# A change to a kernel

A Trainium2 kernel in Tile for eight cores. Each change is traced through the code before it is run; then its result is given, and at the end why.

## The inputs

From the reference program:

~~~python
kernel_name = 'mk_sandwich_d2_jaxref_r4_a6207f'
~~~

The reference program's inputs, by name, type and shape, before any split over the cores:

~~~text
L0_attn_x: bfloat16 [2, 1024, 512]
L0_attn_Wq: bfloat16 [512, 512]
L0_attn_bq: bfloat16 [512]
L0_attn_Wkv: bfloat16 [512, 128]
L0_attn_bkv: bfloat16 [128]
L0_ffn_w1: bfloat16 [1408, 512]
L0_ffn_w2: bfloat16 [1408, 512]
L0_ffn_w3: bfloat16 [512, 1408]
L1_attn_q_w: bfloat16 [512, 512]
L1_attn_kv_w: bfloat16 [256, 512]
L1_attn_c_w: bfloat16 [512, 512]
L1_ffn_w_gate: bfloat16 [512, 2048]
L1_ffn_w_up: bfloat16 [512, 2048]
L1_ffn_w_down: bfloat16 [2048, 512]
~~~

## The kernel

This version passes the check below.

~~~python
import numpy as np
import ml_dtypes
from concourse import mybir
import concourse.bass as bass
BF = mybir.dt.bfloat16
F32 = mybir.dt.float32
I32 = mybir.dt.int32
ACT = mybir.ActivationFunctionType
ALU = mybir.AluOpType
AX = mybir.AxisListType
ALL8 = ("core_a", "core_b", "hbm")
GROUPS = [list(range(8))]
D = 512
NH0 = 1408
HS = NH0 // 8
NI = 2048
EPS = 1e-5
PIECES = ((0, 2), (2, 6), (6, 11))
def input_shard_spec():
    return {
        "L0_ffn_w1": (ALL8, None),
        "L0_ffn_w2": (ALL8, None),
        "L0_ffn_w3": (None, ALL8),
    }
def _tables():
    inv = 1.0 / (10000.0 ** (2.0 * np.arange(16, dtype=np.float32) / 32.0))
    rope = np.zeros((8, 128, 2, 256), np.float32)
    offs = np.zeros((8, 16), np.int32)
    msk = np.zeros((8, 128, 40), np.float32)
    d = np.arange(128) % 32 // 2
    for c in range(8):
        b, j = c // 4, 3 - c % 4
        pos = np.concatenate([np.arange(128) + 128 * j, np.arange(128) + 128 * (7 - j)]).astype(np.float32)
        ang = pos[None, :] * inv[d][:, None].astype(np.float32)
        rope[c, :, 0] = np.cos(ang)
        rope[c, :, 1] = np.sin(ang)
        for t in range(3):
            if j > t:
                core, half, qo = 4 * b + 3 - t, 0, 0
            else:
                core, half, qo = 4 * b + t - j, 1, 128
            offs[c, t] = core * 512 + half * 256
            offs[c, 8 + t] = qo
            msk[c, :, t] = 1.0 if j > t else 0.0
            msk[c, :, 4 + t] = 0.0 if j > t else 1.0
        offs[c, 12] = 4 * b
        for a in range(2):
            own = (j, 7 - j)[a]
            for i in range(8):
                kb = (3 - i % 4, 4 + i % 4)[i // 4]
                msk[c, :, 8 + 16 * a + 2 * i] = 1.0 if kb < own else 0.0
                msk[c, :, 9 + 16 * a + 2 * i] = 1.0 if kb == own else 0.0
    ident = np.eye(128, dtype=np.float32)
    tri = (np.arange(128)[:, None] <= np.arange(128)[None, :]).astype(np.float32)
    i = np.arange(32)
    sel = np.broadcast_to((i[None, None, :] % 4 == np.arange(4)[None, :, None]), (128, 4, 32)).reshape(128, 128)
    p = np.arange(128)
    spread = np.stack([(p[:, None] // 32 == p[None, :] // 32) & (p[:, None] % 32 == r) for r in range(4)], 1).reshape(128, 512)
    bf = ml_dtypes.bfloat16
    cst = np.concatenate([ident, tri, sel.astype(np.float32), spread.astype(np.float32), tri.T, (p[:, None] // 32 == np.arange(4)[None, :]).astype(np.float32)], 1)
    return rope.reshape(8, 128, 512).astype(bf), offs, msk, cst.astype(bf)
def kernel(tc, ins, outs):
    nc = tc.nc
    x, out = ins["L0_attn_x"], outs[0]
    rope_np, offs_np, msk_np, cst_np = _tables()
    rope_d = nc.inline_tensor(rope_np, name="ropetab")
    offs_d = nc.inline_tensor(offs_np, name="offstab")
    msk_d = nc.inline_tensor(msk_np, name="msktab")
    cst_d = nc.inline_tensor(cst_np, name="csttab")
    def after(inst, prereq):
        tc.add_manual_dep(inst.ins, prereq.ins.name,
                          mybir.DependencyInfo(mybir.DependencyClass.Sync, mybir.DependencyReason.DATA), reason="order")
    with tc.sbuf_pool(name="sb", bufs=1) as sb, tc.sbuf_pool(name="wk", bufs=2) as wk, \
         tc.psum_pool(name="pbig", bufs=2) as pbig, tc.psum_pool(name="pacc", bufs=2) as pacc:
        turn = [0]
        def acc(shape, dt=F32):
            turn[0] ^= 1
            return pacc.tile(shape, dt, name="acc" if turn[0] else "bcc")
        nc.scalar.preload_act_table_set("natural_log_exp_and_others")
        kvg = sb.tile([128, 8, 512], BF, name="kvg")
        ofull = [sb.tile([128, 8, n], BF, name=f"ofull{t}") for t, n in ((0, D), (1, D // 2), (2, D // 2))]
        gnorm = sb.tile([1, 8, 1], F32, name="gnorm")
        f0_cm = tc.sbuf_pool(name="f0", bufs=1)
        f0 = f0_cm.__enter__()
        e0_cm = tc.sbuf_pool(name="e0", bufs=1, side="right")
        e0 = e0_cm.__enter__()
        gall = f0.tile([8, 4], F32, name="gall")
        w12g = [f0.tile([128, 8, 8, 16 * (j1 - j0)], BF, name=f"w12g{i}") for i, (j0, j1) in enumerate(PIECES)]
        w3ga = f0.tile([128, 8, D], BF, name="w3ga")
        w3gb = f0.tile([128, 3, D], BF, name="w3gb")
        def bcast(cc, i, dst, src, pat, full, **sizes):
            inc = cc.remote_dma_broadcast_einops(dst, src, remote_sem=cc.sems[i], repeat=pat, sizes=sizes or None)
            cc.wait_inc(cc.sems[i], inc, acquire=[full])
        with tc.collective(replica_groups=GROUPS, shared_outs=[t[:] for t in (gall, *w12g, w3ga, w3gb)], sems=6) as cc:
            w1s = e0.tile([88, 2, D], BF, name="w1s")
            w2s = e0.tile([88, 2, D], BF, name="w2s")
            w3s = e0.tile([128, 4, HS], BF, name="w3s")
            nc.sync.dma_start(out=w1s[:], in_=ins["L0_ffn_w1"].rearrange("(s p) d -> p s d", p=88))
            nc.sync.dma_start(out=w2s[:], in_=ins["L0_ffn_w2"].rearrange("(s p) d -> p s d", p=88))
            nc.sync.dma_start(out=w3s[:], in_=ins["L0_ffn_w3"].rearrange("(o p) h -> p o h", p=128))
            pid = nc.sync.partition_id()
            b_ = pid // 4
            j_ = pid % 4
            xa = sb.tile([128, 2, D], BF, name="xa")
            nc.sync.dma_start(out=xa[:, 0, :], in_=x[bass.ds(b_, 1), bass.ds(384 - j_ * 128, 128), :].rearrange("a p d -> (a p) d"))
            nc.sync.dma_start(out=xa[:, 1, :], in_=x[bass.ds(b_, 1), bass.ds(512 + j_ * 128, 128), :].rearrange("a p d -> (a p) d"))
            cst = sb.tile([128, 1028], BF, name="cst")
            nc.sync.dma_start(out=cst[:], in_=cst_d[:, :])
            ident, tri, sel, spread, low, grp = cst[:, 0:128], cst[:, 128:256], cst[:, 256:384], cst[:, 384:896], cst[:, 896:1024], cst[:, 1024:1028]
            wkv = sb.tile([128, 4, 128], BF, name="wkv")
            nc.sync.dma_start(out=wkv[:], in_=ins["L0_attn_Wkv"].rearrange("(k p) c -> p k c", p=128))
            bkv = sb.tile([1, 128], BF, name="bkv")
            nc.sync.dma_start(out=bkv[:], in_=ins["L0_attn_bkv"][:].unsqueeze(0))
            ones_f = sb.tile([128, 128], F32, name="ones_f")
            nc.vector.memset(ones_f[:], 1.0)
            ones_b = sb.tile([128, 128], BF, name="ones_b")
            nc.vector.memset(ones_b[:], 1.0)
            nhalf = sb.tile([128, 1], F32, name="nhalf")
            nc.vector.memset(nhalf[:], -0.5)
            epst = sb.tile([128, 1], F32, name="epst")
            nc.vector.memset(epst[:], EPS)
            wu_ps = pbig.tile([128, 2, 512], F32, name="big")
            warm = sb.tile([128, 512], BF, name="warm")
            nc.vector.memset(warm[:], 0.0)
            for _ in range(8):
                nc.tensor.matmul(wu_ps[:, 0], lhsT=warm[:, 0:128], rhs=warm[:], start=True, stop=True)
            last = {}
            def switch_tables(name):
                last["table"] = nc.scalar.preload_act_table_set(name)
                after(last["table"], last["act"])
            def ln_coef(src, eps=EPS, on_act=False):
                st = wk.tile([128, 6], F32, name="st", bufs=4)
                mv = wk.tile([128, 2], F32, name="mv", bufs=8)
                ve = wk.tile([128, 1], F32, name="ve", bufs=4)
                rs = wk.tile([128, 1], F32, name="rs", bufs=8)
                nc.vector.bn_stats(st[:], src)
                nc.vector.bn_aggr(mv[:], st[:])
                if on_act:
                    nc.scalar.activation(out=ve[:], in_=mv[:, 1:2], func=ACT.Ln, bias=epst[:], scale=1.0)
                    last["act"] = nc.scalar.activation(out=rs[:], in_=ve[:], func=ACT.Exp, scale=-0.5)
                else:
                    nc.vector.tensor_scalar(out=ve[:], in0=mv[:, 1:2], scalar1=eps, scalar2=None, op0=ALU.add)
                    nc.gpsimd.tensor_tensor(out=rs[:], in0=ve[:], in1=nhalf[:], op=ALU.pow)
                return mv[:, 0:1], rs[:]
            def norm(dst, src, coef):
                nc.vector.tensor_scalar(out=dst, in0=src, scalar1=coef[0], scalar2=coef[1], op0=ALU.subtract, op1=ALU.mult)
            def transpose_to(dst, src, eng="v", nm=None):
                pt = pacc.tile([128, 4, 128], BF, name=nm) if nm else acc([128, 4, 128], BF)
                for k in range(4):
                    last["tp"] = nc.tensor.transpose(out=pt[:, k, :], in_=src[:, k * 128:(k + 1) * 128], identity=ident)
                if eng == "v":
                    nc.vector.tensor_copy(dst, pt[:])
                else:
                    last["act"] = nc.scalar.copy(out=dst, in_=pt[:])
            def add_ln(y, xprev, xnew, eps, on_act=True):
                m, rs = ln_coef(y, eps)
                xs = wk.tile([128, D], F32, name="xs")
                nc.vector.scalar_tensor_tensor(out=xs[:], in0=y, scalar=rs, in1=xprev, op0=ALU.mult, op1=ALU.add)
                xn = wk.tile([128, D], BF, name="xn")
                norm(xn[:], xs[:], ln_coef(xs[:]))
                c = wk.tile([128, 1], F32, name="c")
                nc.vector.scalar_tensor_tensor(out=c[:], in0=m, scalar=-1.0, in1=rs, op0=ALU.mult, op1=ALU.mult)
                if on_act:
                    nc.scalar.activation(out=xnew, in_=xs[:], func=ACT.Identity, bias=c[:], scale=1.0)
                else:
                    nc.vector.tensor_scalar(out=xnew, in0=xs[:], scalar1=c[:], scalar2=None, op0=ALU.add)
                return xn
            ps = sb.tile([128, 3], F32, name="ps")
            nc.vector.memset(ps[:], 0.0)
            junk = e0.tile([128, 2, D], BF, name="junk")
            nc.scalar.activation(out=junk[0:88], in_=w1s[:], func=ACT.Abs, accum_out=ps[0:88, 0:1])
            nc.vector.tensor_reduce(out=ps[0:88, 1:2], in_=w2s[:], axis=AX.XY, op=ALU.add, apply_absolute_value=True)
            nc.scalar.activation(out=junk[:].rearrange("p a b -> p (a b)")[:, 0:4 * HS], in_=w3s[:].rearrange("p o h -> p (o h)"), func=ACT.Abs, accum_out=ps[:, 2:3])
            gp = acc([1, 4])
            nc.tensor.matmul(gp[:, 0:3], lhsT=ones_f[:, 0:1], rhs=ps[:], start=True, stop=True)
            gs = sb.tile([1, 4], F32, name="gs")
            nc.scalar.copy(out=gs[:, 0:3], in_=gp[:, 0:3])
            bcast(cc, 0, gall[:, 0:3], gs[:, 0:3], "R p f -> S (R p) f", gall[:])
            scale_sent = cc.last_trigger
            qws = f0.tile([128, 4, D], BF, name="qws")
            after(nc.sync.dma_start(out=qws[:], in_=ins["L1_attn_q_w"].rearrange("(o p) d -> p o d", p=128)), scale_sent)
            kvws = f0.tile([128, 2, D], BF, name="kvws")
            after(nc.sync.dma_start(out=kvws[:], in_=ins["L1_attn_kv_w"].rearrange("(o p) d -> p o d", p=128)), scale_sent)
            msk = sb.tile([128, 40], F32, name="msk")
            after(nc.sync.dma_start(out=msk[:], in_=msk_d[bass.ds(pid, 1), :, :].rearrange("a p f -> (a p) f")), scale_sent)
            rope = sb.tile([128, 2, 256], BF, name="rope")
            after(nc.sync.dma_start(out=rope[:], in_=rope_d[bass.ds(pid, 1), :, :].rearrange("a p (s f) -> (a p) s f", s=2)), scale_sent)
            x1 = sb.tile([128, 2, D], F32, name="x1")
            xn1T = sb.tile([128, 4, 256], BF, name="xn1T")
            wv = wkv[:].rearrange("p k (g two d) -> p k g two d", g=4, two=2)
            bv = bkv[:].rearrange("o (g two d) -> o g two d", g=4, two=2)
            xns = [wk.tile([128, D], BF, name="xn") for t in range(2)]
            for t in range(2):
                norm(xns[t][:], xa[:, t, :], ln_coef(xa[:, t, :], on_act=True))
            w12r = e0.tile([128, 2, 4, HS], BF, name="w12r")
            pw = pbig.tile([128, 2, 512], F32, name="big")
            pwv = pw[:].bitcast(BF)
            for wi, ws in ((0, w1s), (1, w2s)):
                for k in range(4):
                    for s in range(2):
                        nc.tensor.transpose(out=pwv[:, wi, k * HS + s * 88:k * HS + (s + 1) * 88], in_=ws[:, s, k * 128:(k + 1) * 128], identity=ident[0:88, 0:88])
                nc.scalar.copy(out=w12r[:, wi].rearrange("p k h -> p (k h)"), in_=pwv[:, wi, 0:4 * HS])
            thp = pw[:, 0, 500:504]
            nc.tensor.matmul(thp[:, 0:3], lhsT=ones_f[0:8, :], rhs=gall[:, 0:3], start=True, stop=True)
            th = sb.tile([128, 3], F32, name="th")
            nth = sb.tile([128, 3], F32, name="nth")
            n_el = float(NH0 * D)
            nc.vector.tensor_scalar(out=th[:], in0=thp[:, 0:3], scalar1=0.5 / n_el, scalar2=0.5e-8, op0=ALU.mult, op1=ALU.add)
            nc.vector.tensor_scalar(out=nth[:], in0=thp[:, 0:3], scalar1=-0.5 / n_el, scalar2=-0.5e-8, op0=ALU.mult, op1=ALU.add)
            vps = []
            for t in range(2):
                xnT = wk.tile([128, 4, 128], BF, name="xnT")
                transpose_to(xnT[:], xns[t][:])
                vp = acc([128, 64])
                for k in range(4):
                    nc.tensor.matmul(vp[:], lhsT=xnT[:, k, :], rhs=wv[:, k, :, 1, :], start=(k == 0), stop=False)
                nc.tensor.matmul(vp[:], lhsT=ones_b[0:1, :], rhs=bv[:, :, 1, :], start=False, stop=True)
                vps.append(vp)
            w3ra = e0.tile([128, D], BF, name="w3ra")
            w3rb = e0.tile([48, D], BF, name="w3rb")
            pw = pbig.tile([128, 2, 512], F32, name="big")
            pwv = pw[:].bitcast(BF)
            for o in range(4):
                nc.tensor.transpose(out=pwv[:, 0, o * 128:(o + 1) * 128], in_=w3s[:, o, 0:128], identity=ident)
                nc.tensor.transpose(out=pwv[0:48, 1, o * 128:(o + 1) * 128], in_=w3s[:, o, 128:HS], identity=ident)
            nc.scalar.copy(out=w3ra[:], in_=pwv[:, 0, 0:512])
            nc.scalar.copy(out=w3rb[:], in_=pwv[0:48, 1, 0:512])
            def ternary(dst, src, wi, tmp):
                p = src.shape[0]
                nc.vector.tensor_scalar(out=tmp, in0=src, scalar1=nth[0:p, wi:wi + 1], scalar2=None, op0=ALU.is_lt)
                nc.vector.tensor_scalar(out=dst, in0=src, scalar1=th[0:p, wi:wi + 1], scalar2=None, op0=ALU.is_gt)
                nc.vector.tensor_tensor(out=dst, in0=dst, in1=tmp, op=ALU.subtract)
            jpairs = [(0, 1), (2, 3), (4, 5), (6, 7), (8, 9), (10,)]
            def gather(js):
                i = next(i for i, p in enumerate(PIECES) if p[0] <= js[0] < p[1])
                res = []
                for j in js:
                    jj = j - PIECES[i][0]
                    wj = f0.tile([128, 8, 8, 16], BF, name="wj", bufs=5)
                    nc.vector.tensor_copy(wj[:].rearrange("p w r q -> p r w q"), w12g[i][:, :, :, jj * 16:(jj + 1) * 16])
                    res.append(wj)
                return res
            def send_piece(i):
                j0, j1 = PIECES[i]
                n = 16 * (j1 - j0)
                q = e0.tile([128, 2, 4, n], BF, name=f"w12q{i}")
                tmp = e0.tile([128, 2, 4, n], BF, name=f"w12t{i}")
                for wi in range(2):
                    ternary(q[:, wi], w12r[:, wi, :, j0 * 16:j1 * 16], wi, tmp[:, wi])
                bcast(cc, 1 + i, w12g[i][:].rearrange("p r w f -> p r (w f)"), q[:].rearrange("p w k f -> p (w k f)"), "R p f -> S p R f", w12g[i][:])
            send_piece(0)
            filler = acc([128, 512])
            for _ in range(15):
                nc.tensor.matmul(filler[:], lhsT=warm[:, 0:128], rhs=warm[:], start=True, stop=True)
            for t in range(2):
                vn = wk.tile([128, 4, 1, 16], F32, name="vn")
                norm(vn[:].rearrange("p g o d -> p (g o d)"), vps[t][:], ln_coef(vps[t][:], on_act=True))
                nc.vector.tensor_tensor(out=x1[:, t, :].rearrange("p (g h d) -> p g h d", g=4, h=8),
                                        in0=xa[:, t, :].rearrange("p (g h d) -> p g h d", g=4, h=8),
                                        in1=vn[:].to_broadcast([128, 4, 8, 16]), op=ALU.add)
            for t in range(2):
                xn = wk.tile([128, D], BF, name="xn")
                m, rs = ln_coef(x1[:, t, :], on_act=True)
                nb = wk.tile([128, 1], F32, name="nb")
                nc.vector.scalar_tensor_tensor(out=nb[:], in0=m, scalar=-1.0, in1=rs, op0=ALU.mult, op1=ALU.mult)
                last["act"] = nc.scalar.activation(out=xn[:], in_=x1[:, t, :], func=ACT.Identity, bias=nb[:], scale=rs)
                transpose_to(xn1T[:, :, t * 128:(t + 1) * 128], xn[:], "s")
                if t == 0:
                    filler = acc([128, 4, 128])
                    for _ in range(6):
                        nc.tensor.matmul(filler[:], lhsT=warm[:, 0:128], rhs=xn1T[:, :, 0:128], start=True, stop=True)
            send_piece(1)
            wj0 = gather(jpairs[0])
            send_piece(2)
            w3qa = e0.tile([128, D], BF, name="w3qa")
            w3qb = e0.tile([48, D], BF, name="w3qb")
            w3ta = e0.tile([128, D], BF, name="w3ta")
            w3tb = e0.tile([48, D], BF, name="w3tb")
            ternary(w3qa[:], w3ra[:], 2, w3ta[:])
            ternary(w3qb[:], w3rb[:], 2, w3tb[:])
            bcast(cc, 4, w3ga[:], w3qa[:], "R (j q) o -> S (R q) j o", w3ga[:], j=8, q=16)
            bcast(cc, 5, w3gb[:], w3qb[:], "R (j q) o -> S (R q) j o", w3gb[:], j=3, q=16)
            w3_sent = cc.last_trigger
        with tc.collective(replica_groups=GROUPS, shared_outs=[t[:] for t in (kvg, gnorm, *ofull)], sems=5) as cc:
            qwT = sb.tile([128, 4, D], BF, name="qwT")
            qwR = sb.tile([128, 4, D], BF, name="qwR")
            kvT = sb.tile([128, 4, 256], BF, name="kvT")
            kwR = sb.tile([128, 4, 128], BF, name="kwR")
            cwT = sb.tile([128, 4, D], BF, name="cwT")
            def rotated(dst, src):
                d2 = dst.rearrange("p k (c two) -> p k c two", two=2)
                s2 = src.rearrange("p k (c two) -> p k c two", two=2)
                nc.scalar.mul(out=d2[:, :, :, 0], in_=s2[:, :, :, 1], mul=-1.0)
                nc.scalar.copy(out=d2[:, :, :, 1], in_=s2[:, :, :, 0])
            def prep_kv(k):
                pt = acc([128, 2, 128], BF)
                for o in range(2):
                    nc.tensor.transpose(out=pt[:, o, :], in_=kvws[:, o, k * 128:(k + 1) * 128], identity=ident)
                nc.scalar.copy(out=kvT[:, k, :], in_=pt[:].rearrange("p o c -> p (o c)"))
            def prep_q(k):
                pt = acc([128, 4, 128], BF)
                for o in range(4):
                    nc.tensor.transpose(out=pt[:, o, :], in_=qws[:, o, k * 128:(k + 1) * 128], identity=ident)
                nc.scalar.copy(out=qwT[:, k, :].rearrange("p (r g d) -> p g r d", g=4, r=4), in_=pt[:].rearrange("p g (r d) -> p g r d", r=4))
            def prep_c(r):
                pt = acc([128, 4, 128], BF)
                for o in range(4):
                    nc.tensor.transpose(out=pt[:, o, :], in_=cwp[:, o, r * 128:(r + 1) * 128], identity=ident)
                nc.scalar.copy(out=cwT[:, r, :], in_=pt[:].rearrange("p o c -> p (o c)"))
            prep = [lambda k=k: (prep_kv(k), prep_q(k)) for k in range(4)]
            e0_cm.__exit__(None, None, None)
            f1_cm = tc.sbuf_pool(name="f1", bufs=1, side="right", reuse_waits="tile")
            f1 = f1_cm.__enter__()
            offs = sb.tile([1, 16], I32, name="offs")
            after(nc.sync.dma_start(out=offs[:], in_=offs_d[bass.ds(pid, 1), :]), w3_sent)
            wg = f1.tile([128, 4, NI], BF, name="wg")
            wu = f1.tile([128, 4, NI], BF, name="wu")
            wd = f1.tile([128, 4, 4, D], BF, name="wd")
            cws, cwp = wd[:, 3], wd[:, 2]
            after(nc.sync.dma_start(out=cws, in_=ins["L1_attn_c_w"].rearrange("(o p) d -> p o d", p=128)), w3_sent)
            for k in range(4):
                after(nc.sync.dma_start(out=wg[:, k], in_=ins["L1_ffn_w_gate"][k * 128:(k + 1) * 128, :]), w3_sent)
                after(nc.sync.dma_start(out=wu[:, k], in_=ins["L1_ffn_w_up"][k * 128:(k + 1) * 128, :]), w3_sent)
            switch_tables("exp_and_others")
            hd = f0.tile([128, 11, 256], BF, name="hd")
            def hidden(js, wjs):
                pgu = pbig.tile([128, 2, 2, 256], F32, name="big")
                for jn in range(len(js)):
                    for wi in range(2):
                        for k in range(4):
                            nc.tensor.matmul(pgu[:, jn, wi, :], lhsT=wjs[jn][:, wi * 4 + k].rearrange("p r q -> p (r q)"), rhs=xn1T[:, k, :], start=(k == 0), stop=(k == 3))
                return pgu
            with tc.manual_schedule(engines={mybir.EngineType.PE, mybir.EngineType.Activation, mybir.EngineType.DVE}):
                wjs = [wj0, gather(jpairs[1])]
                pgu = hidden(jpairs[0], wjs.pop(0))
                for n, js in enumerate(jpairs):
                    m = len(js)
                    sg = f0.tile([128, 2, 256], F32, name="sg", bufs=2)
                    after(nc.scalar.activation(out=sg[:, 0:m], in_=pgu[:, 0:m, 0, :], func=ACT.Tanh, scale=0.5), last["table"])
                    if n + 1 < len(jpairs):
                        nxt = hidden(jpairs[n + 1], wjs.pop(0))
                    if prep:
                        prep.pop(0)()
                    if n + 2 < len(jpairs):
                        wjs.append(gather(jpairs[n + 2]))
                    nc.vector.scalar_tensor_tensor(out=hd[:, js[0]:js[0] + m, :], in0=sg[:, 0:m], scalar=1.0, in1=pgu[:, 0:m, 1, :], op0=ALU.add, op1=ALU.mult)
                    pgu = nxt
                o0 = []
                for t in range(2):
                    o = acc([128, D])
                    for j in range(11):
                        w3 = w3ga[:, j, :] if j < 8 else w3gb[:, j - 8, :]
                        nc.tensor.matmul(o[:], lhsT=hd[:, j, t * 128:(t + 1) * 128], rhs=w3, start=(j == 0), stop=(j == 10))
                    o0.append(o)
                idle = acc([128, 512])
                for _ in range(14):
                    nc.tensor.matmul(idle[:], lhsT=warm[:, 0:128], rhs=warm[:], start=True, stop=True)
            rotated(kwR[:], kvT[:, :, 0:128])
            rotated(qwR[:], qwT[:])
            x2 = sb.tile([128, 2, D], F32, name="x2")
            xn2T = sb.tile([128, 4, 256], BF, name="xn2T")
            kvo = sb.tile([128, 512], BF, name="kvo")
            qT = sb.tile([128, 4, 256], BF, name="qT")
            for t in range(2):
                xn = add_ln(o0[t][:], x1[:, t, :], x2[:, t, :], 4 * EPS)
                transpose_to(xn2T[:, :, t * 128:(t + 1) * 128], xn[:], "s")
                if t == 0:
                    idle = pbig.tile([128, 2, 512], F32, name="big")
                    def linger(k, inst):
                        with tc.issue_after(inst.ins):
                            for _ in range(k):
                                nc.tensor.matmul(idle[:, 0], lhsT=warm[:, 0:128], rhs=warm[:], start=True, stop=True)
                    linger(2, last["tp"])
                tk = slice(t * 128, (t + 1) * 128)
                pk = acc([128, 3, 128])
                for i, w in ((0, kvT), (1, kwR)):
                    for k in range(4):
                        nc.tensor.matmul(pk[:, i, :], lhsT=w[:, k, 0:128], rhs=xn2T[:, k, tk], start=(k == 0), stop=(k == 3))
                for k in range(4):
                    last["kv"] = nc.tensor.matmul(pk[:, 2, :], lhsT=xn2T[:, k, tk], rhs=kvT[:, k, 128:256], start=(k == 0), stop=(k == 3))
                if t == 0:
                    linger(4, last["kv"])
                kt1 = wk.tile([128, 128], F32, name="kt1")
                kt2 = wk.tile([128, 128], F32, name="kt2")
                nc.vector.tensor_tensor(out=kt1[:], in0=pk[:, 0, :], in1=rope[:, 0, tk], op=ALU.mult)
                nc.vector.tensor_tensor(out=kt2[:], in0=pk[:, 1, :], in1=rope[:, 1, tk], op=ALU.mult)
                nc.vector.tensor_tensor(out=kvo[:, t * 256:t * 256 + 128], in0=kt1[:], in1=kt2[:], op=ALU.add)
                nc.scalar.copy(out=kvo[:, t * 256 + 128:t * 256 + 256], in_=pk[:, 2, :])
            bcast(cc, 0, kvg[:], kvo[:], "R p f -> S p R f", kvg[:])
            kv_sent = cc.last_trigger
            kv_sent = cc.last_trigger
            f0_cm.__exit__(None, None, None)
            f2_cm = tc.sbuf_pool(name="f2", bufs=1, reuse_waits="tile")
            f2 = f2_cm.__enter__()
            scale = 1.0 / float(np.sqrt(32.0))
            limit = (60.0 / scale) ** 2
            gk_own = sb.tile([1, 1], F32, name="gkown")
            gq = sb.tile([1, 1], F32, name="gq")
            def exp_scale(q2, k2, name):
                ok = sb.tile([1, 1], F32, name=name + "k")
                nc.vector.tensor_scalar(out=ok[:], in0=q2, scalar1=k2, scalar2=limit, op0=ALU.mult, op1=ALU.is_le)
                ps_ = acc([128, 1])
                nc.tensor.matmul(ps_[:], lhsT=ones_f[0:1, :], rhs=ok[:], start=True, stop=True)
                fs = sb.tile([128, 1], F32, name=name + "s")
                nc.vector.tensor_scalar(out=fs[:], in0=ps_[:], scalar1=scale, scalar2=None, op0=ALU.mult)
                return fs, ps_
            def square_sums(nrm, src, n):
                sq = f2.tile([128, 4, 128], BF, name="sq", bufs=2)
                nc.scalar.activation(out=sq[:, 0:n], in_=src, func=ACT.Square)
                for i in range(n):
                    nc.tensor.matmul(nrm[:, i, :], lhsT=sq[:, i, :], rhs=grp, start=True, stop=True)
            def largest(dst, nrm):
                mx = wk.tile([128, 1], BF, name="nmx")
                nc.vector.tensor_reduce(out=mx[:], in_=nrm, axis=AX.XY, op=ALU.max)
                row = acc([1, 128])
                nc.tensor.matmul(row[:], lhsT=mx[:], rhs=ident, start=True, stop=True)
                nc.vector.tensor_reduce(out=dst, in_=row[:], axis=AX.X, op=ALU.max)
            for o in range(4):
                nc.scalar.copy(out=cwp[:, o].rearrange("p (r g d) -> p g r d", g=4, r=4), in_=cws[:, o, :].rearrange("p (g r d) -> p g r d", g=4, r=4))
            knrm = acc([128, 2, 4])
            square_sums(knrm[:], kvo[:].rearrange("p (t f) -> p t f", t=2)[:, :, 0:128], 2)
            largest(gk_own[:], knrm[:])
            bcast(cc, 3, gnorm[:], gk_own[:], "R p f -> S p R f", gnorm[:])
            norm_sent = cc.last_trigger
            qnrm = [acc([128, 4, 4]) for _ in range(2)]
            for t in range(2):
                tk = slice(t * 128, (t + 1) * 128)
                pq = pbig.tile([128, 2, 4, 128], F32, name="big")
                for i, w in ((0, qwT), (1, qwR)):
                    for r in range(4):
                        for k in range(4):
                            last["q"] = nc.tensor.matmul(pq[:, i, r, :], lhsT=w[:, k, r * 128:(r + 1) * 128], rhs=xn2T[:, k, tk], start=(k == 0), stop=(k == 3))
                qt1 = wk.tile([128, 4, 128], BF, name="qt1")
                qt2 = wk.tile([128, 4, 128], BF, name="qt2")
                nc.vector.tensor_tensor(out=qt1[:], in0=pq[:, 0], in1=rope[:, 0, tk].unsqueeze(1).to_broadcast([128, 4, 128]), op=ALU.mult)
                nc.vector.tensor_tensor(out=qt2[:], in0=pq[:, 1], in1=rope[:, 1, tk].unsqueeze(1).to_broadcast([128, 4, 128]), op=ALU.mult)
                nc.vector.tensor_tensor(out=qT[:, :, tk], in0=qt1[:], in1=qt2[:], op=ALU.add)
                square_sums(qnrm[t][:], qT[:, :, tk], 4)
            with tc.issue_after(last["q"].ins):
                for r in range(4):
                    prep_c(r)
            for k in range(4):
                after(nc.sync.dma_start(out=wd[:, k], in_=ins["L1_ffn_w_down"][k * 512:(k + 1) * 512, :].rearrange("(p r) h -> p r h", r=4)), norm_sent)
            gk = sb.tile([1, 1], F32, name="gk")
            nc.vector.tensor_reduce(out=gk[:], in_=gnorm[:].rearrange("p r f -> p (r f)"), axis=AX.X, op=ALU.max)
            gqt = sb.tile([1, 2], F32, name="gqt")
            for t in range(2):
                largest(gqt[:, t:t + 1], qnrm[t][:])
            nc.vector.tensor_tensor(out=gq[:], in0=gqt[:, 0:1], in1=gqt[:, 1:2], op=ALU.max)
            fs_all, ok_ps = exp_scale(gq[:], gk[:], "all")
            okb = sb.tile([128, 1], F32, name="okb")
            nc.vector.tensor_copy(okb[:], ok_ps[:])
            flag = sb.tile([1, 1], I32, name="flag")
            nc.vector.tensor_scalar(out=flag[:], in0=gq[:], scalar1=gk[:], scalar2=limit, op0=ALU.mult, op1=ALU.is_gt)
            vals = {}
            for i, hi_ in [(t, 4096 - 256) for t in range(3)] + [(8 + t, 128) for t in range(3)] + [(12, 4)]:
                vals[i] = nc.gpsimd.value_load(offs[0:1, i:i + 1], min_val=0, max_val=hi_)
            Z, O = [None, None], [None, None]
            slots, n_acc, tot = [], {0: 0, 1: 0}, {}
            qA, qB = qT[:, :, 0:128], qT[:, :, 128:256]
            probs = {}
            def scores(n):
                kb, qb, diag, _ = slots[n]
                P = f2.tile([128, 4, 4, 128], BF, name="P", bufs=4)
                for half in range(2):
                    sp = pbig.tile([128, 2, 4, 128], F32, name="big")
                    for gi in range(2):
                        g = 2 * half + gi
                        nc.tensor.matmul(sp[:, gi], lhsT=kb[32 * g:32 * g + 32, :], rhs=qb[32 * g:32 * g + 32], start=True, stop=True, tile_position=(32 * g, 0))
                    last["act"] = nc.scalar.activation(out=P[:, 2 * half:2 * half + 2], in_=sp[:], func=ACT.Exp, scale=fs_all[:])
                    if half == 0:
                        yield
                if diag:
                    last["tri"] = nc.vector.tensor_tensor(out=P[:].rearrange("p g r q -> p (g r) q"), in0=P[:].rearrange("p g r q -> p (g r) q"),
                                            in1=tri.unsqueeze(1).to_broadcast([128, 16, 128]), op=ALU.mult)
                probs[n] = P
                yield
            def weigh(n):
                P = probs.pop(n)
                for i, (a, vblk, sblk) in enumerate(slots[n][3]):
                    if i == 1:
                        yield
                    st, sp_ = n_acc[a] == 0, n_acc[a] == tot[a] - 1
                    n_acc[a] += 1
                    for g in range(4):
                        nc.tensor.matmul(O[a][32 * g:32 * g + 32], lhsT=vblk[:, 32 * g:32 * g + 32], rhs=P[:, g], start=st, stop=sp_, tile_position=(0, 32 * g))
                    if len(slots[n][3]) == 1:
                        yield
                    for r in range(4):
                        for g in range(4):
                            nc.tensor.matmul(Z[a][32 * g:32 * g + 32], lhsT=sblk[:, 32 * r:32 * r + 32], rhs=P[:, g, r, :], start=st and r == 0, stop=sp_ and r == 3, tile_position=(0, 32 * g))
                yield
            oT = sb.tile([128, 2, 4, 128], BF, name="oT")
            oS = f2.tile([128, 2, 4, 128], BF, name="oS")
            nc.gpsimd.memset(oS[:], 0.0)
            x3 = sb.tile([128, 2, D], F32, name="x3")
            xn3T = sb.tile([128, 2, 4, 128], BF, name="xn3T")
            def invert_sums(a):
                rz = wk.tile([128, 128], BF, name="rz")
                with nc.allow_low_precision(reason="1 / Z is a bf16 matmul operand"):
                    nc.vector.reciprocal(rz[:], Z[a][:])
                return rz
            def finish_attention(a, rz):
                rb = pacc.tile([128, 4, 128], F32, name=("acc", "bcc")[a])
                for r in range(4):
                    nc.tensor.matmul(rb[:, r, :], lhsT=spread[:, r * 128:(r + 1) * 128], rhs=rz[:], start=True, stop=True)
                rbs = wk.tile([128, 4, 128], F32, name="rbs")
                if a == 0:
                    nc.vector.tensor_scalar(out=rbs[:], in0=rb[:], scalar1=okb[:], scalar2=None, op0=ALU.mult)
                else:
                    nc.scalar.mul(out=rbs[:], in_=rb[:], mul=okb[:])
                nc.vector.tensor_tensor(out=oT[:, a], in0=O[a][:], in1=rbs[:], op=ALU.mult)
                nc.vector.tensor_tensor(out=oT[:, a], in0=oT[:, a], in1=oS[:, a], op=ALU.add)
            def safe_attention():
                kst = f2.tile([128, 4, 256], BF, name="P", bufs=4)
                nc.gpsimd.tensor_copy(kst[:], kvg[:, bass.ds(vals[12], 4), 0:256])
                kst2 = f2.tile([128, 4, 256], BF, name="kst")
                nc.gpsimd.tensor_copy(kst2[:], kvg[:, bass.ds(vals[12], 4), 256:512])
                bias = f2.tile([128, 2, 8, 128], BF, name="P", bufs=4)
                for a in range(2):
                    for i in range(8):
                        c0 = 8 + 16 * a + 2 * i
                        nc.vector.tensor_scalar(out=bias[:, a, i, :], in0=low, scalar1=msk[:, c0 + 1:c0 + 2], scalar2=msk[:, c0:c0 + 1], op0=ALU.mult, op1=ALU.add)
                nc.vector.tensor_scalar(out=bias[:], in0=bias[:], scalar1=1.0, scalar2=1e30, op0=ALU.subtract, op1=ALU.mult)
                oq = f2.tile([128, 8, 128], BF, name="d", bufs=2)
                bf_, of_ = bias[:].rearrange("p a i k -> p (a i k)"), oq[:].rearrange("p n c -> p (n c)")
                qf_ = qT[:].rearrange("p r t -> p (r t)")
                blocks = [(kst, kst2)[i // 4][:, i % 4] for i in range(8)]
                with tc.For_i(0, 2, 1) as a, tc.For_i(0, 4, 1) as r:
                    at = r * 256 + a * 128
                    qc = f2.tile([128, 128], BF, name="qc")
                    nc.vector.tensor_copy(qc[:], qf_[:, bass.ds(at, 128)])
                    bc = f2.tile([128, 8, 128], BF, name="sgl", bufs=2)
                    nc.vector.tensor_copy(bc[:].rearrange("p i k -> p (i k)"), bf_[:, bass.ds(a * 1024, 1024)])
                    oc = f2.tile([128, 128], BF, name="oc")
                    for g in range(4):
                        gs_ = slice(32 * g, 32 * g + 32)
                        sp = pbig.tile([128, 2, 4, 128], F32, name="big")
                        for i, kk in ((0, kst), (1, kst2)):
                            nc.tensor.matmul(sp[:, i], lhsT=qc[gs_, :], rhs=kk[gs_, :, 0:128], start=True, stop=True, tile_position=(32 * g, 0))
                        sm = [f2.tile([128, 4, 128], F32, name="h", bufs=3) for _ in range(2)]
                        mx = wk.tile([128, 4], F32, name="mx")
                        for i in range(2):
                            nc.vector.tensor_tensor(out=sm[i][:], in0=sp[:, i], in1=bc[:, 4 * i:4 * i + 4, :], op=ALU.add)
                            nc.vector.tensor_reduce(out=mx[:, i:i + 1], in_=sm[i][:], axis=AX.XY, op=ALU.max)
                        nc.vector.tensor_tensor(out=mx[:, 2:3], in0=mx[:, 0:1], in1=mx[:, 1:2], op=ALU.max)
                        nc.vector.tensor_scalar(out=mx[:, 3:4], in0=mx[:, 2:3], scalar1=-scale, scalar2=None, op0=ALU.mult)
                        pr = f2.tile([128, 8, 128], BF, name="ab", bufs=2)
                        zz = wk.tile([128, 4], F32, name="zz")
                        for i in range(2):
                            nc.scalar.activation(out=pr[:, 4 * i:4 * i + 4, :], in_=sm[i][:], func=ACT.Exp, scale=scale, bias=mx[:, 3:4], accum_out=zz[:, i:i + 1])
                        nc.vector.tensor_tensor(out=zz[:, 2:3], in0=zz[:, 0:1], in1=zz[:, 1:2], op=ALU.add)
                        nc.vector.reciprocal(zz[:, 3:4], zz[:, 2:3])
                        pt = pacc.tile([128, 8, 128], BF, name="acc")
                        for i in range(8):
                            nc.tensor.transpose(out=pt[:, i, :], in_=pr[:, i, :], identity=ident)
                        pT = f2.tile([128, 8, 128], BF, name="up", bufs=2)
                        nc.vector.tensor_copy(pT[:], pt[:])
                        po = pacc.tile([128, 32], F32, name="bcc")
                        for i in range(8):
                            nc.tensor.matmul(po[:], lhsT=pT[:, i, :], rhs=blocks[i][:, 128 + 32 * g:160 + 32 * g], start=(i == 0), stop=(i == 7))
                        nc.vector.tensor_scalar(out=oc[:, gs_], in0=po[:], scalar1=zz[:, 3:4], scalar2=None, op0=ALU.mult)
                    nc.vector.tensor_copy(of_[:, bass.ds(at, 128)], oc[:])
                pt = pacc.tile([128, 8, 128], BF, name="acc")
                for n in range(8):
                    nc.tensor.transpose(out=pt[:, n, :], in_=oq[:, n, :], identity=ident)
                nc.vector.tensor_copy(oS[:].rearrange("p a r t -> p r a t"), pt[:].rearrange("p (r a) t -> p r a t", a=2))
            def project(a):
                po = pacc.tile([128, D], F32, name=("acc", "bcc")[a])
                for r in range(4):
                    nc.tensor.matmul(po[:], lhsT=oT[:, a, r, :], rhs=cwT[:, r, :], start=(r == 0), stop=(r == 3))
                yield
                m, rs = ln_coef(po[:], EPS)
                yield
                xs = wk.tile([128, D], F32, name="xs")
                nc.vector.scalar_tensor_tensor(out=xs[:], in0=po[:], scalar=rs, in1=x2[:, a, :], op0=ALU.mult, op1=ALU.add)
                co = ln_coef(xs[:])
                yield
                xn = wk.tile([128, D], BF, name="xn")
                norm(xn[:], xs[:], co)
                yield xn
                c = wk.tile([128, 1], F32, name="c")
                nc.vector.scalar_tensor_tensor(out=c[:], in0=m, scalar=-1.0, in1=rs, op0=ALU.mult, op1=ALU.mult)
                nc.vector.tensor_scalar(out=x3[:, a, :], in0=xs[:], scalar1=c[:], scalar2=None, op0=ALU.add)
                yield
            def transposed(a, xn):
                transpose_to(xn3T[:, a], xn[:], nm=("acc", "bcc")[a], eng="vs"[a])
            wgv = wg[:].rearrange("p k (b c r) -> p k b r c", b=4, r=4)
            wuv = wu[:].rearrange("p k (b c r) -> p k b r c", b=4, r=4)
            st = [{} for _ in range(8)]
            def U(n):
                a, b = n // 4, n % 4
                if n % 3 != 2:
                    big = pbig.tile([128, 2, 4, 128], F32, name="big")
                    pg = [big[:, 0], big[:, 1]]
                else:
                    pg = [pacc.tile([128, 4, 128], F32, name=nm)[:] for nm in ("acc", "bcc")]
                for wi, w in ((0, wgv), (1, wuv)):
                    for r in range(4):
                        for k in range(4):
                            nc.tensor.matmul(pg[wi][:, r, :], lhsT=w[:, k, b, r, :], rhs=xn3T[:, a, k, :], start=(k == 0), stop=(k == 3))
                st[n]["pg"] = pg
            def S(n):
                pg = st[n].pop("pg")
                sg = f2.tile([128, 4, 128], F32, name="sgl", bufs=2)
                nc.scalar.activation(out=sg[:], in_=pg[0], func=ACT.Silu)
                h = f2.tile([128, 4, 128], F32, name="h", bufs=3)
                if n in (0, 1, 4, 7):
                    nc.vector.tensor_tensor(out=h[:], in0=sg[:], in1=pg[1], op=ALU.mult)
                else:
                    up = f2.tile([128, 4, 128], F32, name="up", bufs=2)
                    nc.scalar.copy(out=up[:], in_=pg[1])
                    nc.gpsimd.tensor_tensor(out=h[:], in0=sg[:], in1=up[:], op=ALU.mult)
                st[n]["h"] = h
            def B(n):
                ab = f2.tile([128, 4, 128], F32, name="ab", bufs=2)
                for r in range(4):
                    nc.scalar.activation(out=ab[:, r, :], in_=st[n]["h"][:, r, :], func=ACT.Abs, scale=1.0 - r * 2.0 ** -22)
                st[n]["ab"] = ab
            def M(n):
                abv = st[n]["ab"][:].rearrange("p (a two) t -> p a two t", two=2)
                hi = f2.tile([128, 2, 128], F32, name="hi", bufs=2)
                lo = f2.tile([128, 2, 128], F32, name="lo", bufs=2)
                nc.vector.tensor_tensor(out=hi[:], in0=abv[:, :, 0, :], in1=abv[:, :, 1, :], op=ALU.max)
                nc.vector.tensor_tensor(out=lo[:], in0=abv[:, :, 0, :], in1=abv[:, :, 1, :], op=ALU.min)
                m1 = f2.tile([128, 128], F32, name="m1", bufs=2)
                m2 = f2.tile([128, 128], F32, name="m2", bufs=2)
                nc.vector.tensor_tensor(out=m1[:], in0=hi[:, 0, :], in1=hi[:, 1, :], op=ALU.min)
                nc.vector.tensor_tensor(out=m2[:], in0=lo[:, 0, :], in1=lo[:, 1, :], op=ALU.max)
                nc.vector.tensor_tensor(out=m1[:], in0=m1[:], in1=m2[:], op=ALU.max)
                st[n]["m"] = m1
            def G(n):
                d = f2.tile([128, 4, 128], F32, name="d", bufs=2)
                (nc.vector if n == 7 else nc.gpsimd).tensor_tensor(out=d[:], in0=st[n].pop("ab")[:], in1=st[n].pop("m")[:].unsqueeze(1).to_broadcast([128, 4, 128]), op=ALU.subtract)
                st[n]["d"] = d
            def X(n):
                nc.vector.scalar_tensor_tensor(out=(hsA, hsB)[n // 4][:, n % 4], in0=st[n].pop("d")[:], scalar=0.0, in1=st[n].pop("h")[:], op0=ALU.is_ge, op1=ALU.mult)
            def busy(k):
                stir = pbig.tile([128, 2, 4, 128], F32, name="big")
                for _ in range(k):
                    nc.tensor.matmul(stir[:, 0], lhsT=warm[:, 0:128], rhs=warm[:], start=True, stop=True)
            def ffn1_down(a, hs):
                of = acc([128, D])
                for b in range(4):
                    if a == 1 and b > 0:
                        busy((0, 4, 3, 1)[b])
                    for r in range(4):
                        nc.tensor.matmul(of[:], lhsT=hs[:, b, r, :], rhs=wd[:, b, r, :], start=(b == 0 and r == 0), stop=(b == 3 and r == 3))
                return of
            def finish_ffn1(a, of):
                m, rs = ln_coef(of[:])
                yield
                y = wk.tile([128, D], F32, name="xs")
                res = wk.tile([128, D], BF, name="res")
                if a == 0:
                    mr = wk.tile([128, 1], F32, name="nb")
                    nc.scalar.mul(out=mr[:], in_=m, mul=rs)
                    nc.scalar.mul(out=mr[:], in_=mr[:], mul=-1.0)
                    nc.scalar.activation(out=y[:], in_=of[:], func=ACT.Identity, bias=mr[:], scale=rs)
                    nc.gpsimd.tensor_tensor(out=res[:], in0=y[:], in1=x3[:, a, :], op=ALU.add)
                    bcast(cc, 1, ofull[0][:], res[:], "R p f -> S p R f", ofull[0][:])
                    for b in range(2):
                        for j in range(4):
                            nc.sync.dma_start(out=out[b, (3 - j) * 128:(4 - j) * 128, :], in_=ofull[0][:, 4 * b + j, :])
                else:
                    for hf in range(2):
                        cs = slice(hf * 256, hf * 256 + 256)
                        nc.vector.tensor_scalar(out=y[:, cs], in0=of[:, cs], scalar1=m, scalar2=rs, op0=ALU.subtract, op1=ALU.mult)
                        nc.vector.tensor_tensor(out=res[:, cs], in0=y[:, cs], in1=x3[:, a, cs], op=ALU.add)
                        bcast(cc, (2, 4)[hf], ofull[1 + hf][:], res[:, cs], "R p f -> S p R f", ofull[1 + hf][:])
                        for b in range(2):
                            (nc.sync, nc.scalar)[b].dma_start(out=out[b, 512:1024, cs].rearrange("(k p) d -> p k d", p=128), in_=ofull[1 + hf][:, 4 * b:4 * b + 4, :])
                yield
            unsafe = nc.values_load(flag[0:1, 0:1], min_val=0, max_val=1)
            with tc.If(unsafe != 0):
                safe_attention()
            with tc.issue_after(norm_sent.ins):
                kvf = kvg[:].rearrange("p r f -> p (r f)")
                dyn = []
                for t in range(3):
                    va = f2.tile([128, 128], BF, name=f"va{t}")
                    vb = f2.tile([128, 128], BF, name=f"vb{t}")
                    oa = f2.tile([128, 128], BF, name=f"oa{t}")
                    ob = f2.tile([128, 128], BF, name=f"ob{t}")
                    qd = f2.tile([128, 4, 128], BF, name=f"qd{t}")
                    kd = f2.tile([128, 256], BF, name=f"kd{t}")
                    nc.gpsimd.tensor_copy(qd[:], qT[:, :, bass.ds(vals[8 + t], 128)])
                    dyn.append((kd, va, vb, oa, ob, qd))
                for t in range(3):
                    kd, va, vb = dyn[t][0:3]
                    nc.gpsimd.tensor_copy(kd[:], kvf[:, bass.ds(vals[t], 256)])
                kst = f2.tile([128, 4, 256], BF, name="kst")
                nc.gpsimd.tensor_copy(kst[:], kvg[:, bass.ds(vals[12], 4), 0:256])
            slots += [
                (kvo[:, 0:128], qA, True, [(0, kvo[:, 128:256], sel)]),
                (kvo[:, 256:384], qB, True, [(1, kvo[:, 384:512], sel)]),
            ]
            for t in range(3):
                kd, va, vb, oa, ob, qd = dyn[t]
                slots.append((kd[:, 0:128], qd[:], False, [(0, va[:], oa[:]), (1, vb[:], ob[:])]))
            for k in range(4):
                slots.append((kst[:, k, 0:128], qB, False, [(1, kst[:, k, 128:256], sel)]))
            tot.update({a: sum(1 for s in slots for c in s[3] if c[0] == a) for a in (0, 1)})
            list(scores(0))
            with tc.issue_after(last["tri"].ins):
                for t in range(3):
                    kd, va, vb, oa, ob = dyn[t][0:5]
                    nc.vector.tensor_scalar(out=oa[:], in0=sel, scalar1=msk[:, t:t + 1], scalar2=None, op0=ALU.mult)
                    nc.vector.tensor_scalar(out=ob[:], in0=sel, scalar1=msk[:, 4 + t:5 + t], scalar2=None, op0=ALU.mult)
                    nc.vector.tensor_scalar(out=va[:], in0=kd[:, 128:256], scalar1=msk[:, t:t + 1], scalar2=None, op0=ALU.mult)
                    nc.vector.tensor_scalar(out=vb[:], in0=kd[:, 128:256], scalar1=msk[:, 4 + t:5 + t], scalar2=None, op0=ALU.mult)
            list(scores(2))
            for a, nm in ((0, "acc"), (1, "bcc")):
                Z[a] = pacc.tile([128, 128], F32, name=nm)
                O[a] = pacc.tile([128, 4, 128], F32, name=nm)
            seq = [0, 2, 3, 4, 1, 5, 6, 7, 8]
            for n in range(9):
                new, old = scores(seq[n + 2]) if n + 2 < 9 else iter((0, 0)), weigh(seq[n])
                for _ in range(2):
                    next(new)
                    next(old)
                if n == 3:
                    finish_attention(0, invert_sums(0))
                    pj = project(0)
                    for _ in range(3):
                        next(pj)
            switch_tables("silu_and_others")
            hsA = f2.tile([128, 4, 4, 128], BF, name="hsA")
            hsB = f2.tile([128, 4, 4, 128], BF, name="hsB")
            E = mybir.EngineType
            with tc.manual_schedule(engines={E.PE, E.DVE, E.Activation, E.Pool}):
                rz = invert_sums(1)
                xnA = next(pj)
                busy(4)
                transposed(0, xnA)
                next(pj)
                busy(2)
                finish_attention(1, rz)
                U(0)
                pj = project(1)
                next(pj)
                U(1)
                S(0)
                next(pj)
                B(0)
                M(0)
                G(0)
                S(1)
                next(pj)
                U(2)
                B(1)
                M(1)
                X(0)
                S(2)
                G(1)
                xnB = next(pj)
                U(3)
                S(3)
                B(2)
                busy(6)
                transposed(1, xnB)
                next(pj)
                M(2)
                X(1)
                G(2)
                busy(2)
                U(4)
                B(3)
                M(3)
                S(4)
                X(2)
                G(3)
                U(5)
                S(5)
                B(4)
                M(4)
                X(3)
                G(4)
                U(6)
                ofA = ffn1_down(0, hsA)
                U(7)
                S(6)
                B(5)
                M(5)
                X(4)
                fa = finish_ffn1(0, ofA)
                next(fa)
                G(5)
                B(6)
                next(fa)
                M(6)
                S(7)
                X(5)
                G(6)
                B(7)
                M(7)
                G(7)
                X(6)
                X(7)
                ofB = ffn1_down(1, hsB)
                fb = finish_ffn1(1, ofB)
                next(fb)
                next(fb)
            f2_cm.__exit__(None, None, None)
            f1_cm.__exit__(None, None, None)
~~~

## The check

Each version is built for the chip and then run in the instruction-level simulator with its race detector on. The run must end, and the outputs must be finite and agree with the reference within bounds. A version can fail by a data race, a semaphore race, a deadlock, NaN or inf, wrong values, a read of memory that it has not written, or a refusal by the build. The simulator fills memory that was never written with NaN and refuses most reads of bytes that still belong to an earlier tile. Tile gives a tile its slot at its first write; tiles of one tag take their slots in the order in which the code first writes them, while other ready work may be reordered; a deadlock over slots is found when the kernel is built.

## Change 1, to the kernel above

~~~diff
--- before.py
+++ after.py
@@ -671,6 +671,9 @@
                         for b in range(2):
                             (nc.sync, nc.scalar)[b].dma_start(out=out[b, 512:1024, cs].rearrange("(k p) d -> p k d", p=128), in_=ofull[1 + hf][:, 4 * b:4 * b + 4, :])
                 yield
+            rouse = pbig.tile([128, 2, 4, 128], F32, name="big")
+            for _ in range(14):
+                nc.tensor.matmul(rouse[:, 0], lhsT=warm[:, 0:128], rhs=warm[:], start=True, stop=True)
             unsafe = nc.values_load(flag[0:1, 0:1], min_val=0, max_val=1)
             with tc.If(unsafe != 0):
                 safe_attention()
@@ -701,7 +704,18 @@
             for k in range(4):
                 slots.append((kst[:, k, 0:128], qB, False, [(1, kst[:, k, 128:256], sel)]))
             tot.update({a: sum(1 for s in slots for c in s[3] if c[0] == a) for a in (0, 1)})
-            list(scores(0))
+            for a, nm in ((0, "acc"), (1, "bcc")):
+                Z[a] = pacc.tile([128, 128], F32, name=nm)
+                O[a] = pacc.tile([128, 4, 128], F32, name=nm)
+            def spin(k):
+                for _ in range(k):
+                    fresh = n_acc[1] == 0
+                    nc.tensor.matmul(O[1][:], lhsT=warm[:, 0:128], rhs=warm[:], start=fresh, stop=fresh)
+            first = scores(0)
+            next(first)
+            spin(4)
+            next(first)
+            spin(4)
             with tc.issue_after(last["tri"].ins):
                 for t in range(3):
                     kd, va, vb, oa, ob = dyn[t][0:5]
@@ -709,16 +723,20 @@
                     nc.vector.tensor_scalar(out=ob[:], in0=sel, scalar1=msk[:, 4 + t:5 + t], scalar2=None, op0=ALU.mult)
                     nc.vector.tensor_scalar(out=va[:], in0=kd[:, 128:256], scalar1=msk[:, t:t + 1], scalar2=None, op0=ALU.mult)
                     nc.vector.tensor_scalar(out=vb[:], in0=kd[:, 128:256], scalar1=msk[:, 4 + t:5 + t], scalar2=None, op0=ALU.mult)
-            list(scores(2))
-            for a, nm in ((0, "acc"), (1, "bcc")):
-                Z[a] = pacc.tile([128, 128], F32, name=nm)
-                O[a] = pacc.tile([128, 4, 128], F32, name=nm)
+            second = scores(2)
+            next(second)
+            spin(4)
+            next(second)
+            spin(4)
+            SP = [(1, 1), (1, 1), (1, 1), (1, 1), (1, 1), (1, 1), (1, 1), (1, 1)]
             seq = [0, 2, 3, 4, 1, 5, 6, 7, 8]
             for n in range(9):
                 new, old = scores(seq[n + 2]) if n + 2 < 9 else iter((0, 0)), weigh(seq[n])
-                for _ in range(2):
+                for i in range(2):
                     next(new)
                     next(old)
+                    if n < 8:
+                        spin(SP[n][i])
                 if n == 3:
                     finish_attention(0, invert_sums(0))
                     pj = project(0)
~~~

### Trace

1. The diff, hunk by hunk.
 - Hunk 1: a tile `rouse` of tag "big" (pool `pbig`, `bufs=2`, [128,2,4,128] F32 = 4 KiB, two banks). 14 matmuls of `warm` go into `rouse[:, 0]`, before `values_load` and the `tc.If`.
 - Hunk 2: the `Z[a]`/`O[a]` `tile()` calls (tags "acc", "bcc") move above `scores(0)`. A new `spin(k)` writes all of `O[1]`. `list(scores(0))` becomes two `next` calls with `spin(4)` after each.
 - Hunk 3: `list(scores(2))` becomes the same form. A table `SP` of 8 pairs is added, the loop variable becomes `i`, and `spin(SP[n][i])` runs for n < 8.

2. `rouse`, space and legality. The tag keeps 2 slots of two banks, and `acc`/`bcc` have 2 slots of one bank each: 4 + 4 = 8 banks, as before. The output `rouse[:, 0]` is [128,4,128], 512 fp32 = 2048 bytes, one bank. `lhsT` is [128,128] and `rhs` is [128,512], both bf16 in SBUF. `warm` comes from `sb`, open to the end, and `nc.vector.memset(warm[:], 0.0)` wrote all of it. The operands are legal and initialised.

3. `rouse`, slots. Is there a cycle on "big"? The preceding owners are `idle` and the two `pq` tiles. `idle`'s last access is a `linger` matmul in the t == 0 trip. Each `pq` is last read by the `qt1`/`qt2` multiplies, which need only `rope` and the matmuls. None of these wait on code after `rouse`. The tile has no reader, so its release follows its own 14 writes. The `sp` tiles inside the If, or `scores(0)`'s first `sp`, then take a slot. No cycle appears.

4. `rouse` against row-tiled matmuls. Score matmuls use `tile_position=(32 * g, 0)`, whereas `rouse` uses the full array. Could a score write hit the bank while a `rouse` write is in flight? The Trainium skill's PSUM page warns about concurrent TensorE writes from different row tiles of one tiling mode. A K=128 matmul occupies all four row groups, so it is not another small row tile running beside the score tile. The TensorE page has MATMULs starting and ending in program order. Between the two also stands the slot release; the PE's own load of `flag` is traced between them too, but does not wait for matmuls in flight. No printed line puts both in flight as separate row tiles.

5. Generators. Does two-step `next` still finish `scores`? The first `next(first)` runs half 0 through the Exp and stops at `if half == 0: yield`. The second runs half 1, then, since slot 0 has diag True, `last["tri"] = ...`, then `probs[n] = P`, then the last `yield`. Nothing follows that yield, so `probs[0]` and `last["tri"]` exist before `issue_after(last["tri"].ins)`. For `scores(2)` diag is False, and the second step sets `probs[2]`. Closed by `probs[n] = P`.

6. First writes of "bcc". Previously `O[1]` was first written in `weigh(2)`, followed by `Z[1]`. Now `O[1]` is first written by the first `spin(4)`, and `Z[1]` still in `weigh(2)`. The tag order stays O, Z. For "acc" it is `O[0]`, `Z[0]` in `weigh(0)`, unchanged. Which earlier tiles must go first? Among those of both tags are the `acc(...)` tiles of the norms, `ps_` (read by `fs` and `okb`), the `prep_c` tiles (read by the copy to `cwT`) and `po` in the If. Each has a reader traced before `spin`, and none needs attention results. Between the first spin and `invert_sums(1)`, does any line request "bcc"? `scores` uses "big"; at n == 3, `finish_attention(0, ...)` and `project(0)` take `("acc", "bcc")[a]` with a = 0, so "acc". The two bcc slots hold `O[1]` and `Z[1]`. After `invert_sums(1)` the `Z[1]` slot goes to `rb`. Holding `O[1]` earlier blocks nobody.

7. Spin values: can zeros erase a real sum? `fresh = n_acc[1] == 0` is evaluated at trace time.
 - Before the loop: 16 spins, all with start=True, stop=True; `O[1]` is zeros.
 - n=0, slot 0, single entry for a=0: the first `next(old)` issues `O[0]`, the second `Z[0]`. `n_acc[1]` is 0, so both spins overwrite zeros.
 - n=1, slot 2, entries (0, ...) and (1, ...): the first `next(old)` does a=0 and reaches `if i == 1: yield`. The spin is fresh. The second `next(old)` takes st=True, sets `n_acc[1]` to 1 and issues all four g with start=True before yielding. The next spin has start=False, stop=False.
 No fresh spin follows the first real a=1 write.

8. Do the later spins add exactly? The PSUM page says a start matmul clears the bits of the bank on the quadrants it writes and sets those of its columns. The four g calls cover quadrants 0 to 3 and 512 columns each (`P[:, g]` is [128,4,128]). So every bit is set when the non-fresh spin of step 7 lands, and it adds 0·0 sums. `warm` is finite, so no NaN arises. `Z[1]` is in another bank and is untouched.

9. Middle and last trips. `tot[1]` counts slot 1, slots 2 to 4 and the four `kst` slots: 8. At n=3 (slot 4) `n_acc[1]` becomes 3 and `n_acc[0]` becomes 4 = `tot[0]`, so `finish_attention(0)` reads closed sums; spins never touch `O[0]`. At n=4, slot 1 takes `n_acc[1]` to 4 with st False. At n=7 it becomes 7, stop still False, then two spins. At n=8 `if n < 8` skips the spin; O is issued with `sp_` True (index 7 == 8-1). The final write therefore closes the group and no spin follows it. `SP[7][1]` is the last index used, in range.

10. Reordering and readers. Could the scheduler move a spin past `weigh`'s start=True? Both write overlapping `O[1]` bytes, so the write-after-write dependence keeps program order, and MATMULs complete in order. `weigh` uses `tile_position=(0, 32 * g)` with K = 128: column tiles only, so no row-tile conflict with the full-array spin. The first reader of `O[1]` is `nc.vector.tensor_tensor(out=oT[:, a], in0=O[a][:], ...)` with a = 1, after all writers. No other engine touches that bank in between.

11. Names. The loop variable `i` is not read afterwards at kernel level; nested functions bind their own. `first`, `second`, `spin` and `SP` shadow nothing used later. The new matmuls wait on no DMA or remote semaphore, so the collectives keep their waits.

12. Weighing. The riskiest new access is the spin into `O[1]` during its accumulation. It is closed by `fresh = n_acc[1] == 0`, by zero operands, and by `if n < 8` leaving the stop to the real matmul. A smaller doubt is a builder check on unread or interleaved groups. The forecast is that the version passes.

Verdict before the run: it passes the check (chance of passing: 88 in 100).

### Result

The version passed the check.

## Why change 1 passed

A near version deadlocked:

~~~text
concourse.bass_interp.DeadlockException: Deadlock detected!
Tile bcc_1096 (needed by I-1014, BassTileConditionalBlock from kernel.py::683) is waiting for a slot of tag 'bcc' (without tag= or offset=, a tile's tag is its name) of pool 'pacc' (bufs=2); only 1 of that tag's slots is held (by bcc_985), but this control-flow block can't start until as many are free as its body uses.
If the tiles on a line above must be live at the same time, raise bufs= for their tag or give some of them another tag.
Core 0, ins I-1259, InstTensorCopy from kernel.py::701 deadlocked waiting for instruction I-1018, InstTensorCopy from kernel.py::518 to start in instruction I-1259
[cut]
~~~

From that version to this one:

~~~diff
--- before.py
+++ after.py
@@ -672,12 +672,7 @@
                             (nc.sync, nc.scalar)[b].dma_start(out=out[b, 512:1024, cs].rearrange("(k p) d -> p k d", p=128), in_=ofull[1 + hf][:, 4 * b:4 * b + 4, :])
                 yield
-            for a, nm in ((0, "acc"), (1, "bcc")):
-                Z[a] = pacc.tile([128, 128], F32, name=nm)
-                O[a] = pacc.tile([128, 4, 128], F32, name=nm)
-            def spin(k):
-                for _ in range(k):
-                    fresh = n_acc[1] == 0
-                    nc.tensor.matmul(O[1][:], lhsT=warm[:, 0:128], rhs=warm[:], start=fresh, stop=fresh)
-            spin(14)
+            rouse = pbig.tile([128, 2, 4, 128], F32, name="big")
+            for _ in range(14):
+                nc.tensor.matmul(rouse[:, 0], lhsT=warm[:, 0:128], rhs=warm[:], start=True, stop=True)
             unsafe = nc.values_load(flag[0:1, 0:1], min_val=0, max_val=1)
             with tc.If(unsafe != 0):
@@ -710,4 +705,11 @@
                 slots.append((kst[:, k, 0:128], qB, False, [(1, kst[:, k, 128:256], sel)]))
             tot.update({a: sum(1 for s in slots for c in s[3] if c[0] == a) for a in (0, 1)})
+            for a, nm in ((0, "acc"), (1, "bcc")):
+                Z[a] = pacc.tile([128, 128], F32, name=nm)
+                O[a] = pacc.tile([128, 4, 128], F32, name=nm)
+            def spin(k):
+                for _ in range(k):
+                    fresh = n_acc[1] == 0
+                    nc.tensor.matmul(O[1][:], lhsT=warm[:, 0:128], rhs=warm[:], start=fresh, stop=fresh)
             first = scores(0)
             next(first)
~~~

The place most likely to break is the PSUM slot of `O[1]`, tag "bcc" of `pacc` (`bufs=2`). `safe_attention` allocates `po = pacc.tile([128, 32], F32, name="bcc")`, and `tc.If(unsafe != 0)` is scheduled as one unit. The message gives the deciding rule: the block "can't start until as many are free as its body uses".

The near version ran `spin(14)` before the `If`, so `O[1]` took its slot there. `O[1]` is kept until `finish_attention(1, rz)` reads it, after the `If`. The message names the holder only as `bcc_985`, but `O[1]` is the only "bcc" tile whose first write the repair moves past the `If`. One of the two slots was still free, which is fewer than the body uses (`po` is allocated once for each of four `g`). The other slot is freed only by later code, so the block can never start: a deadlock found at build time.

This version writes `rouse` there instead, tag "big". Only its 14 matmuls touch it, so its slot frees without any later code. `O[1]` gets its first write in the first `spin(4)`, after the `If`.

The spins themselves are harmless: `warm` is zero, `fresh` holds only until `weigh` first increments `n_acc[1]`, and later spins add zero. The PSUM page's rule covers this: a matmul without start accumulates where the bits are set. Slot 8 closes the group, and `if n < 8` bars a spin there.

On a chip. No chip run of this version is shown, and a pass in the simulator leaves that open.

The trace in hindsight. The forecast was right. The steps hold. Steps 7 to 9 decided the values: 16 spins before the loop, three more fresh ones, then zero adds up to n=7, with 8 contributions to `O[1]`. Steps 3 and 6 decided the slots; step 6 puts "`po` in the If" before the first spin, but does not state that the block must find its slots free before starting, and step 12 ranks the accumulation as riskier. Step 4's "PE's own load of `flag`" rests on how `values_load` lowers, which is not printed. Step 12's doubt about a builder check on interleaved groups is settled by the pass.

To carry over. When filler matmuls are moved ahead of a `tc.If`, check whether they first-write a long-lived tile whose tag the block's body also uses; if that leaves fewer free slots than the body uses, and the held one is freed only after the block, the block deadlocks.
